# A change to a kernel

A Trainium2 kernel in Tile. Each change is traced through the code before it is run; then its result is given, and at the end why.

## The inputs

From the reference program:

~~~python
kernel_name = 'mk_adaln_ffn_d2_seqx_r8_82e8f0'
~~~

The reference program's inputs, by name, type and shape:

~~~text
x: float32 [8, 128, 512]
itok_B_0_7: int32 [8]
itok_B_3_7: int32 [8]
L0_cond_W: float32 [512, 512]
L0_cond_Wr: float32 [8, 512]
L0_cond_A: float32 [8, 16, 512]
L0_cond_B: float32 [8, 512, 16]
L0_ffn_qweight_gu: uint32 [64, 2752]
L0_ffn_qzeros_gu: uint32 [4, 344]
L0_ffn_scales_gu: float32 [4, 2752]
L0_ffn_g_idx_gu: int32 [512]
L0_ffn_qweight_down: uint32 [172, 512]
L0_ffn_qzeros_down: uint32 [10, 64]
L0_ffn_scales_down: float32 [10, 512]
L0_ffn_g_idx_down: int32 [1376]
L1_cond_weight: float32 [8, 512, 512]
L1_ffn_ln_w: float32 [512]
L1_ffn_gate_w: float32 [1792, 512]
L1_ffn_up_w: float32 [1792, 512]
L1_ffn_down_w: float32 [512, 1792]
~~~

## The kernel

This version passes the check below.

~~~python
from contextlib import ExitStack
import numpy as np
import concourse.bacc as bacc
import concourse.bass as bass
import concourse.tile as tile
from concourse import mybir
from concourse._compat import with_exitstack
from concourse.bass_utils import run_bass_kernel_spmd
from concourse.engine_type import EngineType
from concourse.masks import make_identity
F32 = mybir.dt.float32
F32R = mybir.dt.float32r
I32 = mybir.dt.int32
U32 = mybir.dt.uint32
U16 = mybir.dt.uint16
BF16 = mybir.dt.bfloat16
AF = mybir.ActivationFunctionType
ALU = mybir.AluOpType
P = 128
B, T, D = 8, 128, 512
NT = B * T
TB = 512
NTB = NT // TB
NWARM = 13
KC = D // P
E, R = 8, 16
LANG_BIAS = 5.0
SCALING = 2.0
RMS_EPS = 1e-5
INTER0 = 1376
NW = INTER0 // 8
NJ0 = 11
CH0 = [P] * 10 + [INTER0 - 10 * P]
NG_GU = 4
NG_D = 10
BLOCKS0 = [(0, 4), (4, 8), (8, 11)]
INTER1 = 1792
NJ1 = INTER1 // P
BLOCKS1 = [(0, 4), (4, 8), (8, 11), (11, 14)]
EPS = 2.0**-12
HSCALE = 1.0 - 2.0**-13
DSCALE = -EPS / (1.0 + EPS)
HLSCALE = -(1.0 + EPS) / EPS
FAR = 2.0**12
LEAST, MOST = 2.0**-60, 2.0**60
NGOOD = KC + NJ0 + 3 * (2 * NJ0 + KC)
def network(tc: tile.TileContext, a, out, by_groups, flag=None):
    with ExitStack() as ctx:
        network_in(ctx, tc, a, out, by_groups, flag)
def network_in(ctx, tc, a, out, by_groups, flag):
    nc = tc.nc
    const = ctx.enter_context(tc.tile_pool(name="const", bufs=1, side="left"))
    psum = ctx.enter_context(tc.tile_pool(name="psum", bufs=4, space=bass.MemoryType.PSUM))
    def pair(name):
        return psum.tile([P, 2, 512], F32, tag="ps", name=name)
    def bank(name):
        return pair(name)[:, 0, :]
    def banks_of(name, n):
        some = [pair(name) for _ in range(n // 2)]
        return [x[:, i, :] for x in some for i in range(2)]
    xT = const.tile([P, KC, NT], F32, name="xT")
    a3 = [const.tile([P, KC, NT], F32R, name=f"a{i}") for i in range(2)]
    cond_stack, h_stack, w1_stack, ad_stack = (ExitStack() for _ in range(4))
    cp = cond_stack.enter_context(tc.tile_pool(name="cond", bufs=1, side="right"))
    def behind(inst, other):
        info = mybir.DependencyInfo(mybir.DependencyClass.NoSync, mybir.DependencyReason.SCHED_ONLY)
        tc.add_manual_dep(inst.ins, other.ins.name, info, reason="order")
    queues = {"act": [], "dve": []}
    load = {"act": 0.0, "dve": 0.0}
    clock = [0.0]
    def charge(engine, us):
        load[engine] = max(load[engine], clock[0] - 0.3) + us
    def took(engine, n):
        return 0.1 + n / 1000 if engine == "act" else 0.15 + n / 950
    def queue(engine, name, us, fn, place=None, at=0.0):
        q = queues[engine]
        q.insert(len(q) if place is None else place, (name, us, at, fn))
    def run(engine, i):
        name, us, _, fn = queues[engine].pop(i)
        charge(engine, us)
        fn()
    def pump(slack=0.4):
        for engine, q in queues.items():
            while load[engine] < clock[0] + slack:
                now = max(load[engine], clock[0])
                ready = [i for i, task in enumerate(q) if task[2] <= now]
                if not ready:
                    break
                run(engine, ready[0])
    def flush(name):
        for engine in ("act", "dve", "act", "dve"):
            while any(task[0] == name for task in queues[engine]):
                run(engine, 0)
    def spent(n):
        clock[0] += 0.2326 * n
        pump(-0.6)
    def rescale(ps, by):
        n = ps.free_size()
        engine = min(load, key=lambda e: max(load[e], clock[0]) + took(e, n))
        charge(engine, took(engine, n))
        if engine == "act":
            nc.scalar.activation(ps, ps, AF.Copy, scale=by)
        else:
            nc.vector.tensor_scalar(ps, ps, by, None, ALU.mult)
    def queue_split(name, x, parts):
        n = x.free_size()
        hi, lo = parts[:2]
        def low():
            nc.vector.tensor_tensor(lo, x, hi.bitcast(F32), ALU.subtract)
            if len(parts) == 3:
                queue("dve", name, took("dve", n), diff, place=0)
        def diff():
            nc.vector.scalar_tensor_tensor(
                parts[2], lo.bitcast(F32), -1.0 / EPS, hi.bitcast(F32), ALU.mult, ALU.add
            )
        def high():
            nc.scalar.activation(hi, x, AF.Copy, scale=HSCALE)
            queue("dve", name, took("dve", n), low, place=0, at=load["act"] + 0.3)
        queue("act", name, took("act", n), high, place=0, at=clock[0] + 0.6)
    xsrc = a["xT"].rearrange("(c p) t -> p c t", p=P)
    wa = cp.tile([P, KC, E + E * R], F32, name="wa")
    wT = cp.tile([P, KC, D], F32, name="wT")
    bT = cp.tile([P, D], F32, name="bT")
    g_idx = const.tile([P, KC + NJ0], I32, name="g_idx")
    ids = const.tile([P, 2, B], I32, name="ids")
    shifts = const.tile([P, 2], U16, name="shifts")
    def load_x(c, tb):
        cols = slice(tb * TB, (tb + 1) * TB)
        (nc.sync, nc.scalar)[c % 2].dma_start(out=xT[:, c, cols], in_=xsrc[:, c, cols])
    nc.sync.dma_start(out=wa, in_=a["WA"])
    for c in (1, 0, 3, 2):
        load_x(c, 0)
    for half, eng in enumerate((nc.sync, nc.scalar)):
        cs = slice(2 * half, 2 * half + 2)
        eng.dma_start(out=wT[:, cs, :], in_=a["WT"][:, cs, :])
    nc.sync.dma_start(out=ids[:, 0, :], in_=a["ids0"].partition_broadcast(P))
    for c in (1, 0, 3, 2):
        load_x(c, 1)
    nc.scalar.dma_start(out=bT, in_=a["BT"])
    nc.sync.dma_start(out=shifts, in_=a["shifts"])
    nc.sync.dma_start(out=g_idx[:, :KC], in_=a["g_idx_gu"])
    nc.sync.dma_start(out=g_idx[:, KC:], in_=a["g_idx_d"])
    nc.sync.dma_start(out=ids[:, 1, :], in_=a["ids1"].partition_broadcast(P))
    ones = cp.tile([P, TB], BF16, name="ones")
    nc.vector.memset(ones, 1.0)
    idle = bank("idle")
    for _ in range(NWARM):
        nc.tensor.matmul(idle, lhsT=ones[:, :P], rhs=ones, start=True, stop=True)
    iota_p = const.tile([P, 1], I32, name="iota_p")
    nc.gpsimd.iota(iota_p, pattern=[[0, 1]], base=0, channel_multiplier=1)
    iota_e = const.tile([P, E], I32, name="iota_e")
    nc.gpsimd.iota(iota_e, pattern=[[1, E]], base=0, channel_multiplier=0)
    ident = const.tile([P, P], F32, name="ident")
    make_identity(nc, ident)
    eps = const.tile([P, 1], F32, name="eps")
    nc.gpsimd.memset(eps, RMS_EPS)
    ln_w = const.tile([P, KC], F32, name="ln_w")
    def in_range(dst, src, n, name):
        wrap = const.tile(list(src.shape), F32, name=f"wrap_{name}")
        nc.vector.tensor_scalar(wrap, src, 0.0, float(n), ALU.is_lt, ALU.mult)
        nc.vector.tensor_tensor(wrap, wrap, src, ALU.add)
        nc.vector.tensor_scalar(dst, wrap, 0.0, float(n - 1), ALU.max, ALU.min)
    idx = const.tile([P, KC + NJ0], I32, name="idx")
    row1 = const.tile([P, B], I32, name="row1")
    def indices():
        in_range(idx[:, :KC], g_idx[:, :KC], NG_GU, "gu")
        in_range(idx[:, KC:], g_idx[:, KC:], NG_D, "d")
        lora = const.tile([P, B], F32, name="lora")
        in_range(lora, ids[:, 1, :], E, "l1")
        nc.vector.scalar_tensor_tensor(
            row1, lora, float(P), iota_p.to_broadcast([P, B]), ALU.mult, ALU.add
        )
    def gather(dst, table, at):
        return nc.gpsimd.indirect_dma_start(
            out=dst,
            out_offset=None,
            in_=table,
            in_offset=bass.IndirectOffsetOnAxis(ap=at, axis=0),
        )
    ebc = iota_e[:, None, :].to_broadcast([P, TB // T, E])
    def experts(tb):
        got = []
        for i, ps in enumerate(banks_of("experts", TB // T // 2)):
            ps = ps[:, : 2 * (E + E * R)].rearrange("p (b n) -> p b n", b=2)
            for k in range(2):
                b = tb * (TB // T) + 2 * i + k
                for c in range(KC):
                    nc.tensor.matmul(
                        ps[:, k, :],
                        lhsT=xT[:, c, b * T : (b + 1) * T],
                        rhs=wa[:, c, :],
                        start=(c == 0),
                        stop=(c == KC - 1),
                    )
            got.append(ps)
        return got
    def gated(tb, banks):
        nb = TB // T
        ct = lambda shape, name, dt=F32: cp.tile(shape, dt, tag=name, bufs=2, name=name)
        logits = ct([P, nb, E], "logits")
        tok = ids[:, 0, tb * nb : (tb + 1) * nb, None]
        nc.vector.tensor_tensor(logits, tok.to_broadcast([P, nb, E]), ebc, ALU.is_equal)
        for i, ps in enumerate(banks):
            some = logits[:, 2 * i : 2 * i + 2, :]
            nc.vector.scalar_tensor_tensor(some, some, LANG_BIAS, ps[:, :, :E], ALU.mult, ALU.add)
        top = ct([P, nb, 8], "top")
        topi = ct([P, nb, 8], "topi", U32)
        for b in range(nb):
            nc.vector.max(top[:, b, :], logits[:, b, :])
            nc.vector.max_index(topi[:, b, :], top[:, b, :], logits[:, b, :])
        w = ct([P, 2, nb, 1], "w")
        dif = ct([P, nb, 1], "dif")
        ex = ct([P, nb, 1], "ex")
        nc.vector.tensor_tensor(dif, top[:, :, 1:2], top[:, :, 0:1], ALU.subtract)
        nc.scalar.activation(ex, dif, AF.Exp)
        nc.vector.tensor_scalar(dif, ex, 1.0, None, ALU.add)
        nc.vector.reciprocal(dif, dif)
        nc.vector.tensor_scalar(w[:, 0], dif, SCALING, None, ALU.mult)
        nc.vector.tensor_tensor(w[:, 1], w[:, 0], ex, ALU.mult)
        gates = ct([P, nb, E], "gates")
        second = ct([P, nb, E], "second")
        for n, g in enumerate((gates, second)):
            nc.vector.tensor_tensor(g, topi[:, :, n : n + 1].to_broadcast([P, nb, E]), ebc, ALU.is_equal)
            nc.vector.tensor_tensor(g, g, w[:, n].to_broadcast([P, nb, E]), ALU.mult)
        nc.vector.tensor_tensor(gates, gates, second, ALU.add)
        hg = ct([P, nb, E * R], "hg")
        for i, ps in enumerate(banks):
            some = slice(2 * i, 2 * i + 2)
            nc.vector.tensor_tensor(
                hg[:, some, :].rearrange("p b (e r) -> p b e r", e=E),
                ps[:, :, E:].rearrange("p b (e r) -> p b e r", e=E),
                gates[:, some, :, None].to_broadcast([P, 2, E, R]),
                ALU.mult,
            )
        return hg
    def base_of(tb):
        got = banks_of("base", KC)
        for m in range(KC):
            for c in range(KC):
                nc.tensor.matmul(
                    got[m],
                    lhsT=wT[:, c, m * P : (m + 1) * P],
                    rhs=xT[:, c, tb * TB : (tb + 1) * TB],
                    start=(c == 0),
                    stop=False,
                )
        return got
    def low_rank(base, hg):
        pg = bank("hgT")
        for i in range(TB // T):
            nc.tensor.transpose(pg[:, i * T : (i + 1) * T], hg[:, i, :], ident)
        hgT = cp.tile([P, TB], F32, tag="hgT", bufs=2, name="hgT_sb")
        nc.scalar.copy(hgT, pg)
        for m in range(KC):
            nc.tensor.matmul(
                base[m], lhsT=bT[:, m * P : (m + 1) * P], rhs=hgT, start=False, stop=True
            )
    def nibble(dst, src, s):
        nc.vector.tensor_scalar(dst, src, 4 * s, 15, ALU.logical_shift_right, ALU.bitwise_and)
    def own_nibble(dst, src, k):
        nc.vector.tensor_scalar(
            dst, src, shifts[: dst.shape[0], k // 10 : k // 10 + 1], 15,
            ALU.logical_shift_right, ALU.bitwise_and,
        )
    def zeros_gu(zq, qz, s, j0, j1):
        w = CH0[j0] // 8
        dst = zq.rearrange("p a j (s i) -> p a j s i", s=8)[:, :, :, s, :]
        src = qz[:, s // 4, :, 16 * j0 : 16 * j0 + (j1 - j0) * w]
        nibble(dst, src.rearrange("p a (j i) -> p a j i", i=w), s % 4)
    def zeros_d(zq, qz, r):
        nibble(zq[:, :, r * P : (r + 1) * P], qz, r)
    def differences(dst, wq, zq):
        nc.vector.scalar_tensor_tensor(dst, wq, 1.0, zq, ALU.subtract, ALU.subtract)
    def quantised(dst, wq, zq, n):
        differences(
            dst.rearrange("p c (h n) -> p (c h) n", n=n), wq.rearrange("p c (h n) -> p (c h) n", n=n), zq
        )
    def by_groups_of_scales():
        gu_stack = ExitStack()
        gup = gu_stack.enter_context(tc.tile_pool(name="gup", bufs=1, side="left"))
        sc = const.tile([P, 2 * NJ0, NG_GU], F32, name="sc")
        scd = const.tile([P, KC, NG_D], F32, name="scd")
        qz = gup.tile([P, 2, 2 * KC, NW], U16, name="qz")
        qws, qwds, wqs, dqs, zqs, wds, h2 = {}, {}, {}, {}, {}, {}, {}
        def load_qw(j0, j1):
            n0, n1 = 2 * P * j0, 2 * P * j0 + 2 * sum(CH0[j0:j1])
            t = gup.tile([P, KC, 4 * P], U16, tag="qw", bufs=2, name="qw")
            nc.sync.dma_start(out=t[:, :, : n1 - n0], in_=a["qw_gu"][:, :, n0:n1])
            for j in range(j0, j1):
                at = 2 * P * (j - j0)
                qws[j] = t[:, :, at : at + 2 * CH0[j]]
        pairs0 = [(j, min(j + 2, NJ0)) for j in range(0, NJ0, 2)]
        load_qw(*pairs0[0])
        nc.sync.dma_start(
            out=qz.rearrange("p h a w -> p (h a w)"), in_=a["qzb_gu"].partition_broadcast(P)
        )
        load_qw(*pairs0[1])
        nc.sync.dma_start(out=sc, in_=a["sc_gu_T"])
        nc.sync.dma_start(out=scd, in_=a["sc_d_T"])
        nc.sync.dma_start(out=ln_w, in_=a["ln_w"])
        qzd = gup.tile([P, NJ0, P], U16, name="qzd")
        nc.sync.dma_start(
            out=qzd.rearrange("p k n -> p (k n)"), in_=a["qzb_d"].partition_broadcast(P)
        )
        def queue_zeros(j0, j1, name):
            w = CH0[j0]
            zq = gup.tile([P, 2 * KC, j1 - j0, w], U16, tag="zq", bufs=2, name="zq")
            for j in range(j0, j1):
                zqs[j] = zq[:, :, j - j0, :]
            for s in range(8):
                queue("dve", name, 0.1 + 0.06 * (j1 - j0), lambda s=s: zeros_gu(zq, qz, s, j0, j1))
        def queue_weights(j, name):
            n = CH0[j]
            wq = gup.tile([P, KC, 2 * n], U16, tag="wq", bufs=2, name="wq")
            dq = gup.tile([P, KC, 2 * n], F32R, tag="dq", bufs=4, name="dq")
            dqs[j] = dq.rearrange("p c (h n) -> p c h n", n=n)
            queue("dve", name, 0.4, lambda: own_nibble(wq, qws[j], 0))
            for c in range(0, KC, 2):
                cs = slice(c, c + 2)
                zs = slice(2 * c, 2 * c + 4)
                queue(
                    "dve", name, 0.68,
                    lambda cs=cs, zs=zs: quantised(dq[:, cs], wq[:, cs], zqs[j][:, zs], n),
                )
        def load_down(k0, k1):
            qwds[k0] = gup.tile([P, k1 - k0, D], U16, tag="qwd", bufs=2, name="qwd")
            nc.sync.dma_start(out=qwds[k0], in_=a["qw_d"][:, k0:k1, :])
        def queue_down(k0, k1, name):
            nk = k1 - k0
            wq = gup.tile([P, nk, D], U16, tag="wqd", bufs=1, name="wqd")
            zq = gup.tile([P, nk, D], U16, tag="zqd", bufs=1, name="zqd")
            tail = k1 == NJ0
            whole = nk - 1 if tail else nk
            queue("dve", name, 0.18 * nk, lambda: own_nibble(wq[:, :whole], qwds[k0][:, :whole], 0))
            if tail:
                n = CH0[-1]
                queue("dve", name, 0.2, lambda: own_nibble(wq[:n, whole], qwds[k0][:n, whole], 10))
            for r in range(4):
                queue("dve", name, 0.35, lambda r=r: zeros_d(zq, qzd[:, k0:k1, :], r))
            for k in range(k0, k1):
                wds[k] = hp.tile([P, D], F32R, tag="wd", bufs=4, name="wd")
                n = CH0[k]
                queue(
                    "dve", name, 0.7,
                    lambda k=k, n=n: differences(wds[k][:n], wq[:n, k - k0], zq[:n, k - k0]),
                )
        ratio = const.tile([P, 2 * NJ0, NG_GU - 1], F32, name="ratio")
        ratio_d = const.tile([P, KC, NG_D - 1], F32, name="ratio_d")
        def ratios():
            for r, s in ((ratio, sc), (ratio_d, scd)):
                nc.vector.tensor_tensor(r, s[:, :, 1:], s[:, :, 1:], ALU.mult)
                nc.vector.tensor_scalar(r, r, LEAST**2, None, ALU.is_lt)
                nc.vector.tensor_tensor(r, r, s[:, :, 1:], ALU.add)
                nc.vector.reciprocal(r, r)
                nc.vector.tensor_tensor(r, r, s[:, :, :-1], ALU.mult)
        def gu_products(ps, j, half, c, tb):
            for i in range(2):
                nc.tensor.matmul(
                    ps,
                    lhsT=dqs[j][:, c, half, :],
                    rhs=a3[i][:, c, tb * TB : (tb + 1) * TB],
                    start=(c == 0 and i == 0),
                    stop=(i == 1),
                    skip_group_check=(c > 0),
                )
            spent(2)
        def gu_final(ps, j, half, sl, h, width):
            n = CH0[j]
            s = sc[:n, 2 * j + half, NG_GU - 1 :]
            if half == 0:
                charge("act", took("act", width))
                last_silu[0] = nc.scalar.activation(sl, ps, AF.Silu, scale=s)
            else:
                charge("dve", took("dve", width))
                nc.vector.scalar_tensor_tensor(h, ps, s, sl, ALU.mult, ALU.mult)
        def h_tiles(j):
            n = CH0[j]
            sl = gup.tile([P, 2, TB], F32, tag="sl", bufs=2, name="sl")[:n]
            h = gup.tile([P, 2, TB], F32, tag="h", bufs=2, name="h")[:n]
            h2[j] = [hp.tile([P, 2, TB], F32R, tag=f"h{i}", bufs=4, name=f"h{i}")[:n] for i in range(2)]
            return sl, h
        def gate_up_pair(j0, j1):
            sums = {(j, half): pair(("gate", "up")[half])[: CH0[j]] for j in (j0, j1) for half in range(2)}
            tiles = {j: h_tiles(j) for j in (j0, j1)}
            for c in range(KC):
                for (j, half), ps in sums.items():
                    for tb in range(NTB):
                        gu_products(ps[:, tb], j, half, c, tb)
                    if c < KC - 1:
                        rescale(ps, ratio[: CH0[j], 2 * j + half, c : c + 1])
                    else:
                        sl, h = tiles[j]
                        gu_final(ps, j, half, sl, h, 1024)
                        if half == 1:
                            queue_split(f"h{j}", h, h2[j])
                    pump()
        def gate_up_one(j):
            sums = [pair(name)[: CH0[j]] for name in ("gate", "up")]
            sl, h = h_tiles(j)
            for c in range(KC):
                for tb in range(NTB):
                    for half, ps in enumerate(sums):
                        gu_products(ps[:, tb], j, half, c, tb)
                        if c < KC - 1:
                            rescale(ps[:, tb], ratio[: CH0[j], 2 * j + half, c : c + 1])
                        else:
                            gu_final(ps[:, tb], j, half, sl[:, tb], h[:, tb], TB)
                            if half == 1:
                                queue_split(f"h{j}", h[:, tb], [x[:, tb] for x in h2[j]])
                        pump()
        def down(k0, k1):
            sums = [pair("down") for _ in range(KC)]
            last = k1 == NJ0
            for k in range(k0, k1):
                n = CH0[k]
                ends = k == k1 - 1
                group = min(k, NG_D - 1)
                def one(m, tb):
                    for i in range(2):
                        nc.tensor.matmul(
                            sums[m][:, tb],
                            lhsT=wds[k][:n, m * P : (m + 1) * P],
                            rhs=h2[k][i][:, tb],
                            start=(k == k0 and i == 0),
                            stop=(i == 1),
                            skip_group_check=(k > k0),
                        )
                    spent(2)
                def final(x, m, ps):
                    charge("dve", took("dve", ps.free_size()))
                    nc.vector.scalar_tensor_tensor(x, ps, scd[:, m, group : group + 1], x, ALU.mult, ALU.add)
                if last and ends:
                    for tb in range(NTB):
                        for m in range(KC):
                            one(m, tb)
                            final(xT[:, m, tb * TB : (tb + 1) * TB], m, sums[m][:, tb])
                            pump()
                    continue
                for m in range(KC):
                    for tb in range(NTB):
                        one(m, tb)
                    if ends:
                        final(xT[:, m, :].rearrange("p (b t) -> p b t", b=2), m, sums[m])
                    elif min(k + 1, NG_D - 1) > group:
                        rescale(sums[m], ratio_d[:, m, k : k + 1])
                    pump()
        def split_condition(tb, base):
            cols = slice(tb * TB, (tb + 1) * TB)
            for m in range(KC):
                hi, lo = (x[:, m, cols] for x in a3)
                nc.scalar.activation(hi, base[m], AF.Copy, scale=HSCALE)
                nc.vector.tensor_tensor(lo, base[m], hi.bitcast(F32), ALU.subtract)
        def verdict():
            want = const.tile([P, KC + NJ0], I32, name="want")
            nc.gpsimd.iota(want[:, :KC], pattern=[[1, KC]], base=0, channel_multiplier=0)
            nc.gpsimd.iota(want[:, KC : KC + NG_D], pattern=[[1, NG_D]], base=0, channel_multiplier=0)
            nc.gpsimd.iota(want[:, KC + NG_D :], pattern=[[0, 1]], base=NG_D - 1, channel_multiplier=0)
            good = const.tile([P, NGOOD], F32, name="good")
            nc.vector.tensor_tensor(good[:, : KC + NJ0], idx, want, ALU.is_equal)
            ns = 2 * NJ0 + KC
            ends = {}
            for name, op in (("least", ALU.min), ("most", ALU.max)):
                t = ends[name] = const.tile([P, ns], F32, name=name)
                for part, s in ((t[:, : 2 * NJ0], sc), (t[:, 2 * NJ0 :], scd)):
                    nc.vector.tensor_reduce(part, s, mybir.AxisListType.X, op, apply_absolute_value=True)
            got = [good[:, KC + NJ0 + i * ns : KC + NJ0 + (i + 1) * ns] for i in range(3)]
            nc.vector.scalar_tensor_tensor(got[0], ends["least"], FAR, ends["most"], ALU.mult, ALU.is_ge)
            nc.vector.tensor_scalar(got[1], ends["least"], LEAST, None, ALU.is_ge)
            nc.vector.tensor_scalar(got[2], ends["most"], MOST, None, ALU.is_le)
            count = const.tile([P, 2], F32, name="count")
            nc.vector.memset(count, 1.0)
            nc.vector.tensor_reduce(count[:, 1:2], good, mybir.AxisListType.X, ALU.add)
            return count
        with tc.manual_schedule(engines={EngineType.PE, EngineType.DVE, EngineType.Activation}):
            hg0 = gated(0, experts(0))
            base0 = base_of(0)
            queue_zeros(0, 4, "zeros")
            for j in range(2):
                queue_weights(j, f"w{j}")
            flush("w1")
            experts1 = experts(1)
            low_rank(base0, hg0)
            hg1 = gated(1, experts1)
            split_condition(0, base0)
            base1 = base_of(1)
            indices()
            ratios()
            count = verdict()
            low_rank(base1, hg1)
            split_condition(1, base1)
            met = bank("met")[:1, :1]
            nc.tensor.matmul(met, lhsT=count[:, 0:1], rhs=count[:, 1:2], start=True, stop=True)
            nc.vector.tensor_scalar(flag[:1], met, float(NGOOD * P), None, ALU.is_lt)
            cond_stack.close()
            first_w1()
            hp = h_stack.enter_context(tc.tile_pool(name="h0", bufs=1, side="right"))
            load_down(*BLOCKS0[0])
            load_down(*BLOCKS0[1])
            for p, (j0, j1) in enumerate(pairs0):
                if p + 2 < len(pairs0):
                    load_qw(*pairs0[p + 2])
                for j in range(j0, j1):
                    flush(f"w{j}")
                if j0 in (0, 4):
                    queue_zeros(j0 + 4, min(j0 + 8, NJ0 - 1), "zeros")
                if j0 == 8:
                    queue_zeros(10, 11, "zeros")
                block = next(((k0, k1) for k0, k1 in BLOCKS0 if k1 == j1 or k1 == j1 + 1), None)
                if block is not None and j1 - j0 == 2:
                    queue_down(*block, f"d{block[0]}")
                for j in range(j1, min(j1 + 2, NJ0)):
                    queue_weights(j, f"w{j}")
                if j1 - j0 == 2:
                    gate_up_pair(j0, j1 - 1)
                else:
                    gate_up_one(j0)
                for k0, k1 in BLOCKS0:
                    if k1 != j1:
                        continue
                    for k in range(k0, k1):
                        flush(f"h{k}")
                    flush(f"d{k0}")
                    if k0 == 0:
                        load_down(*BLOCKS0[2])
                    if k1 < NJ0:
                        down(k0, k1)
            gu_stack.close()
            open_l1()
            down(*BLOCKS0[-1])
    def in_float32():
        gp_stack = ExitStack()
        gp = gp_stack.enter_context(tc.tile_pool(name="gp", bufs=1, side="left"))
        ax = gp.tile([P, KC, NT], F32, name="ax")
        for tb in range(NTB):
            hg = gated(tb, experts(tb))
            base = base_of(tb)
            low_rank(base, hg)
            for m in range(KC):
                nc.scalar.copy(ax[:, m, tb * TB : (tb + 1) * TB], base[m])
        indices()
        cond_stack.close()
        h0 = h_stack.enter_context(tc.tile_pool(name="h0", bufs=1, side="right")).tile([P, NJ0, NT], F32, name="h0")
        sg = gp.tile([P, KC, 2 * INTER0], F32, name="sg")
        qz = gp.tile([P, 2, 2 * KC, NW], U16, name="qz")
        for c in range(KC):
            gather(sg[:, c, :], a["sc_gu"], idx[:, c : c + 1])
            for h in range(2):
                some = qz[:, h, 2 * c : 2 * c + 2, :].rearrange("p a w -> p (a w)")
                gather(some, a[f"qz_gu{h}"], idx[:, c : c + 1])
        for j in range(NJ0):
            n = CH0[j]
            cols = slice(2 * P * j, 2 * P * j + 2 * n)
            qw, wq = (gp.tile([P, KC, 2 * n], U16, tag=x, bufs=2, name=x) for x in ("qw", "wq"))
            zq = gp.tile([P, 2 * KC, 1, n], U16, tag="zq", bufs=2, name="zq")
            w = gp.tile([P, KC, 2 * n], F32, tag="w", bufs=2, name="w")
            nc.sync.dma_start(out=qw, in_=a["qw_gu"][:, :, cols])
            own_nibble(wq, qw, 0)
            for s in range(8):
                zeros_gu(zq, qz, s, j, j + 1)
            quantised(w, wq, zq[:, :, 0, :], n)
            nc.vector.tensor_tensor(w, w, sg[:, :, cols], ALU.mult)
            for tb in range(NTB):
                sums = []
                for half in range(2):
                    sums.append(bank(("gate", "up")[half])[:n])
                    for c in range(KC):
                        nc.tensor.matmul(
                            sums[half],
                            lhsT=w[:, c, half * n : (half + 1) * n],
                            rhs=ax[:, c, tb * TB : (tb + 1) * TB],
                            start=(c == 0),
                            stop=(c == KC - 1),
                        )
                t = gp.tile([P, TB], F32, tag="t", bufs=2, name="t")[:n]
                last_silu[0] = nc.scalar.activation(t, sums[0], AF.Silu)
                nc.vector.tensor_tensor(h0[:n, j, tb * TB : (tb + 1) * TB], sums[1], t, ALU.mult)
        gp_stack.close()
        with tc.tile_pool(name="gd", bufs=1, side="left") as gd:
            wd = gd.tile([P, NJ0, D], F32, name="wd")
            qzd = gd.tile([P, NJ0, P], U16, name="qzd")
            qwd = gd.tile([P, NJ0, D], U16, name="qwd")
            nc.sync.dma_start(out=qwd, in_=a["qw_d"])
            for k in range(NJ0):
                n = CH0[k]
                at = idx[:, KC + k : KC + k + 1]
                gather(wd[:, k, :], a["sc_d"], at)
                gather(qzd[:, k, :], a["qz_d"], at)
                wq, zq = (gd.tile([P, 1, D], U16, tag=x, bufs=2, name=x) for x in ("wq", "zq"))
                dq = gd.tile([P, D], F32, tag="dq", bufs=2, name="dq")
                own_nibble(wq[:n, 0], qwd[:n, k], k)
                for r in range(4):
                    zeros_d(zq[:n], qzd[:n, k : k + 1, :], r)
                differences(dq[:n], wq[:n, 0], zq[:n, 0])
                nc.vector.tensor_tensor(wd[:n, k, :], wd[:n, k, :], dq[:n], ALU.mult)
            for tb in range(NTB):
                cols = slice(tb * TB, (tb + 1) * TB)
                for m in range(KC):
                    ps = bank("down0")
                    for k in range(NJ0):
                        nc.tensor.matmul(
                            ps,
                            lhsT=wd[: CH0[k], k, m * P : (m + 1) * P],
                            rhs=h0[: CH0[k], k, cols],
                            start=(k == 0),
                            stop=(k == NJ0 - 1),
                        )
                    nc.vector.tensor_tensor(xT[:, m, cols], xT[:, m, cols], ps, ALU.add)
        h_stack.close()
        nc.sync.dma_start(out=ln_w, in_=a["ln_w"])
        first_w1()
        open_l1()
    w3, w1s, wgus, pools = {}, {}, {}, {}
    last_silu = [None]
    def load_w1(b):
        w1s[b] = pools["w1"].tile([P, KC * D], F32, tag="w1", bufs=3, name="w1")
        gather(w1s[b], a["w1"], row1[:, b : b + 1])
    def load_wgu(j):
        wgus[j] = pools["l1"].tile([P, KC, 2 * P], F32, tag="wgu", bufs=2, name="wgu")
        nc.sync.dma_start(out=wgus[j], in_=a["wgu1"][j])
    def weights(parts, raw, name=None, soon=True, at=0.0):
        hi, lo, di = parts
        n = raw.free_size()
        def high():
            nc.scalar.activation(hi, raw, AF.Copy, scale=HSCALE)
        def scaled():
            nc.scalar.activation(raw, raw, AF.Copy, scale=1.0 / EPS)
            if name is not None:
                for i, fn in enumerate((low, diff)):
                    queue("dve", name, took("dve", n), fn, place=i if soon else None, at=load["act"] + 0.3)
        def low():
            nc.vector.scalar_tensor_tensor(lo, hi.bitcast(F32), -1.0 / EPS, raw, ALU.mult, ALU.add)
        def diff():
            nc.vector.tensor_tensor(di, hi.bitcast(F32), lo.bitcast(F32), ALU.subtract)
        if name is None:
            for fn in (high, scaled, low, diff):
                fn()
        else:
            for i, fn in enumerate((high, scaled)):
                queue("act", name, took("act", n), fn, place=i if soon else None, at=at)
    def prepare(j, name=None):
        w3[j] = [
            pools["l1"].tile([P, KC, 2 * P], F32R, tag=f"w{i}", bufs=2, name=f"w{i}") for i in range(3)
        ]
        weights(w3[j], wgus.pop(j), name)
    def first_w1():
        pools["w1"] = w1_stack.enter_context(tc.tile_pool(name="w1", bufs=1, side="right"))
        for b in range(3):
            load_w1(b)
    def open_l1():
        pools["l1"] = ctx.enter_context(tc.tile_pool(name="l1", bufs=1, side="left"))
        pools["ad"] = ad_stack.enter_context(tc.tile_pool(name="ad", bufs=1, side="left"))
        a3.append(pools["l1"].tile([P, KC, NT], F32R, name="a2"))
        for j in range(2):
            load_wgu(j)
    if by_groups:
        by_groups_of_scales()
    else:
        in_float32()
    h_stack.close()
    root = const.tile([P, 1], F32, name="root")
    behind(nc.scalar.activation(root, eps, AF.Sqrt), last_silu[0])
    for j in range(2):
        prepare(j)
        load_wgu(j + 2)
    l1, ad = pools["l1"], pools["ad"]
    last_root = [None]
    def adapt(b):
        ps = bank("adapt")
        wt = w1s.pop(b)
        for c in range(KC):
            nc.tensor.matmul(
                ps,
                lhsT=xT[:, c, b * T : (b + 1) * T],
                rhs=wt[:, c * D : (c + 1) * D],
                start=(c == 0),
                stop=(c == KC - 1),
            )
        sq = ad.tile([P, D], F32, tag="t0", bufs=2, name="sq")
        ss = ad.tile([P, 1], F32, tag="ss", bufs=3, name="ss")
        nc.scalar.activation(sq, ps, AF.Square, accum_out=ss)
        last_root[0] = nc.scalar.activation(ss, ss, AF.Sqrt, bias=eps, scale=1.0 / D)
        nc.vector.reciprocal(ss, ss)
        nx = ad.tile([P, D], F32, tag="t1", bufs=2, name="nx")
        nc.vector.tensor_scalar(nx, ps, ss, None, ALU.mult)
        return nx
    def normed(b, nx):
        pt = bank("nxT")
        for c in range(KC):
            nc.tensor.transpose(pt[:, c * T : (c + 1) * T], nx[:, c * P : (c + 1) * P], ident)
        raw = ad.tile([P, KC, T], F32, tag="raw", bufs=2, name="raw")
        nc.vector.tensor_tensor(
            raw,
            pt.rearrange("p (c t) -> p c t", c=KC),
            ln_w[:, :, None].to_broadcast([P, KC, T]),
            ALU.mult,
        )
        hi, lo, di = (x[:, :, b * T : (b + 1) * T] for x in a3)
        nc.scalar.activation(hi, raw, AF.Copy, scale=HSCALE)
        nc.vector.tensor_tensor(lo, raw, hi.bitcast(F32), ALU.subtract)
        nc.vector.scalar_tensor_tensor(
            di, lo.bitcast(F32), -1.0 / EPS, hi.bitcast(F32), ALU.mult, ALU.add
        )
    prev = None
    for b in range(B):
        nx = adapt(b)
        if b + 3 < B:
            load_w1(b + 3)
        if prev is not None:
            normed(b - 1, prev)
        prev = nx
    behind(nc.scalar.activation(root, root, AF.Silu), last_root[0])
    w1_stack.close()
    f1 = ctx.enter_context(tc.tile_pool(name="f1", bufs=1, side="right"))
    load["act"] = load["dve"] = clock[0]
    d3, h3 = {}, {}
    def gu_sums(ps, j, half, tb, which):
        for i in which:
            for c in range(KC):
                nc.tensor.matmul(
                    ps,
                    lhsT=w3[j][i][:, c, half * P : (half + 1) * P],
                    rhs=a3[i][:, c, tb * TB : (tb + 1) * TB],
                    start=(i == 2 and c == 0),
                    stop=(c == KC - 1 and i != 0),
                    skip_group_check=(i != 2),
                )
        spent(KC * len(which))
    def gu_done(ps, half, sl, h):
        n = ps.free_size()
        if half == 0:
            charge("act", took("act", n))
            nc.scalar.activation(sl, ps, AF.Silu, scale=1.0 + EPS)
        else:
            charge("dve", took("dve", n))
            nc.vector.scalar_tensor_tensor(h, ps, 1.0 + EPS, sl, ALU.mult, ALU.mult)
    def begin_chunk(j):
        sums = [pair(name) for name in ("gate", "up")]
        sl, h = (f1.tile([P, 2, TB], F32, tag=x, bufs=2, name=x) for x in ("sl", "h"))
        h3[j] = [f1.tile([P, 2, TB], F32R, tag=f"h{i}", bufs=4, name=f"h{i}") for i in range(3)]
        return j, sums, sl, h
    def gate_up(chunk, tbs=slice(0, NTB), between=None):
        j, sums, sl, h = chunk
        for which in ((2,), (0, 1)):
            for half in range(2):
                for tb in range(tbs.start, tbs.stop):
                    gu_sums(sums[half][:, tb], j, half, tb, which)
                if which == (2,):
                    rescale(sums[half][:, tbs], DSCALE)
                else:
                    gu_done(sums[half][:, tbs], half, sl[:, tbs], h[:, tbs])
                pump()
            if between is not None:
                between()
                between = None
        if tbs.stop == NTB:
            queue_split(f"h{j}", h, h3[j])
    def load_down(j0, j1):
        raws = {}
        for k0 in range(j0, j1, 2):
            k1 = min(k0 + 2, j1)
            raws[k0, k1] = fd.tile([P, 2, D], F32, tag="wd", bufs=2, name="wd1")[:, : k1 - k0]
            nc.sync.dma_start(out=raws[k0, k1], in_=a["wd1"][:, k0:k1, :])
        return raws
    def prepare_down(raws):
        for (k0, k1), raw in raws.items():
            t = [fd.tile([P, 2, D], F32R, tag=f"d{i}", bufs=2, name=f"d{i}")[:, : k1 - k0] for i in range(3)]
            for k in range(k0, k1):
                d3[k] = [x[:, k - k0] for x in t]
            weights(t, raw, "down", soon=False, at=clock[0] + 8.0)
    def down(j0, j1):
        sums = [pair("down") for _ in range(KC)]
        last = j1 == NJ1
        def one(m, tb, j, which):
            for i in which:
                nc.tensor.matmul(
                    sums[m][:, tb],
                    lhsT=d3[j][i][:, m * P : (m + 1) * P],
                    rhs=h3[j][i][:, tb],
                    start=(i == 0 and j == j0),
                    stop=(j == j1 - 1 and i != 0),
                    skip_group_check=(i == 2),
                )
            spent(len(which))
        def done(m, x, ps):
            charge("dve", took("dve", ps.free_size()))
            nc.vector.scalar_tensor_tensor(x, ps, -EPS, x, ALU.mult, ALU.add)
        for js in (range(j0, j1 - 1), range(j1 - 1, j1)):
            for m in range(KC):
                for tb in range(NTB):
                    for j in js:
                        one(m, tb, j, (0, 1))
                if j1 - 1 in js:
                    rescale(sums[m], HLSCALE)
                pump()
        halves = [slice(0, 1), slice(1, 2)] if last else [slice(0, 2)]
        for tbs in halves:
            for m in range(KC):
                for tb in range(tbs.start, tbs.stop):
                    for j in range(j0, j1):
                        one(m, tb, j, (2,))
                x = xT[:, m, :].rearrange("p (b t) -> p b t", b=NTB)[:, tbs]
                done(m, x, sums[m][:, tbs])
                if last:
                    cols = slice(tbs.start * TB, tbs.stop * TB)
                    eng = (nc.scalar, nc.sync)[m % 2]
                    eng.dma_start(out=out[m * P : (m + 1) * P, cols], in_=xT[:, m, cols])
                pump()
    with tc.manual_schedule(engines={EngineType.PE, EngineType.DVE, EngineType.Activation}):
        for j0, j1 in BLOCKS1:
            for j in range(j0, j1):
                if j > 0 and j + 1 < NJ1:
                    prepare(j + 1, f"w{j + 1}")
                    if j + 3 < NJ1:
                        load_wgu(j + 3)
                flush(f"w{j}")
                if j == 0:
                    two = [begin_chunk(i) for i in range(2)]
                    first, second = slice(0, 1), slice(1, 2)
                    gate_up(two[0], first, between=lambda: normed(B - 1, prev))
                    ad_stack.close()
                    fd = ctx.enter_context(tc.tile_pool(name="fd", bufs=1, side="left"))
                    gate_up(two[1], first)
                    gate_up(two[0], second)
                    gate_up(two[1], second)
                elif j > 1:
                    flush(f"h{j - 2}")
                    gate_up(begin_chunk(j))
                if j == max(j0, 1):
                    prepare_down(load_down(j0, j1))
            flush("down")
            for j in range(j0, j1):
                flush(f"h{j}")
            down(j0, j1)
@with_exitstack
def adaln_ffn_kernel(ctx: ExitStack, tc: tile.TileContext, a, out):
    nc = tc.nc
    outer = ctx.enter_context(tc.tile_pool(name="outer", bufs=1, side="left"))
    flag = outer.tile([P, 1], I32, name="flag")
    network(tc, a, out, True, flag)
    again = nc.values_load(flag[:1, :], min_val=0, max_val=1)
    with tc.If(again > 0, preferred_fallthrough_block=False, name="again"):
        network(tc, a, out, False)
def hidden_order(w, axis):
    return by_nibbles(w, axis, [16] * KC)
def by_nibbles(w, axis, words):
    w = np.moveaxis(np.asarray(w), axis, 0)
    parts, at = [], 0
    for n in words:
        part = w[at : at + 8 * n]
        parts.append(part.reshape(n, 8, *w.shape[1:]).swapaxes(0, 1).reshape(part.shape))
        at += 8 * n
    return np.moveaxis(np.concatenate(parts), 0, axis)
def x_order(w, axis):
    w = np.moveaxis(np.asarray(w), axis, 0)
    rest = w.shape[1:]
    w = np.moveaxis(w.reshape(64, 2, 4, *rest), (2, 1), (0, 1)).reshape(D, *rest)
    return np.moveaxis(w, 0, axis)
def x_order_undone(w):
    return np.moveaxis(w.reshape(4, 2, 64, -1), (0, 1), (2, 1)).reshape(D, -1)
def pairs(w):
    w = np.ascontiguousarray(w).astype("<u4").view("<u2")
    return w.reshape(w.shape[0], -1, 2).transpose(0, 2, 1)
def inner_order(w, axis):
    return by_nibbles(w, axis, [n // 8 for n in CH0])
def by_partition(qw, words):
    halves = pairs(qw)
    chunks_, at = [], 0
    for n in words:
        part = np.concatenate([halves[at : at + n, s // 4] for s in range(8)])
        chunks_.append(np.pad(part, ((0, P - len(part)), (0, 0)), mode="edge"))
        at += n
    return np.stack(chunks_, axis=1)
def by_output(s):
    s = np.pad(s, ((0, 0), (0, -s.shape[1] % P)), mode="edge")
    return s.reshape(len(s), -1, P).transpose(2, 1, 0)
def gate_up_order(w):
    n = w.shape[0]
    gate, up = (inner_order(h, 1) for h in (w[:, :INTER0], w[:, INTER0:]))
    cols = []
    for j, width in enumerate(CH0):
        cols += [gate[:, P * j : P * j + width], up[:, P * j : P * j + width]]
    return np.concatenate(cols, axis=1).reshape(n, 2 * INTER0)
def chunks(w):
    return w.reshape(-1, P, w.shape[1]).transpose(1, 0, 2)
def laid_out(i):
    sc = gate_up_order(i["L0_ffn_scales_gu"])
    sc_halves = [inner_order(h, 1) for h in (i["L0_ffn_scales_gu"][:, :INTER0], i["L0_ffn_scales_gu"][:, INTER0:])]
    sc_d = x_order(i["L0_ffn_scales_down"], 1)
    qz = pairs(i["L0_ffn_qzeros_gu"])
    qz_d = np.ascontiguousarray(pairs(i["L0_ffn_qzeros_down"])).reshape(NG_D, P)
    g_d = np.pad(inner_order(i["L0_ffn_g_idx_down"], 0), (0, P - CH0[10]), mode="edge")
    gate, up = (i[k].reshape(NJ1, P, KC, P).transpose(0, 3, 2, 1) for k in ("L1_ffn_gate_w", "L1_ffn_up_w"))
    p = np.arange(P)
    d = {
        "xT": x_order(i["x"].reshape(NT, D), 1).T,
        "ids0": i["itok_B_0_7"],
        "ids1": i["itok_B_3_7"],
        "WT": chunks(x_order(hidden_order(i["L0_cond_W"], 0), 1).T),
        "WA": chunks(
            x_order(np.concatenate([i["L0_cond_Wr"], i["L0_cond_A"].reshape(E * R, D)]), 1).T
        ),
        "BT": hidden_order(i["L0_cond_B"], 1).transpose(0, 2, 1).reshape(E * R, D),
        "shifts": np.stack([4 * (p // 16 % 4), 4 * (p // 12 % 4)], axis=1).astype(np.uint16),
        "qw_gu": by_partition(gate_up_order(i["L0_ffn_qweight_gu"]), [16] * KC),
        "qz_gu0": qz[:, 0],
        "qz_gu1": qz[:, 1],
        "qzb_gu": qz.transpose(1, 0, 2).reshape(-1),
        "sc_gu": sc,
        "sc_gu_T": np.stack([by_output(h) for h in sc_halves], axis=2).reshape(P, 2 * NJ0, NG_GU),
        "g_idx_gu": hidden_order(i["L0_ffn_g_idx_gu"], 0).reshape(KC, P).T,
        "qw_d": by_partition(x_order(i["L0_ffn_qweight_down"], 1), [n // 8 for n in CH0]),
        "qz_d": qz_d,
        "qzb_d": np.concatenate([qz_d, qz_d[-1:]]).reshape(-1),
        "sc_d": sc_d,
        "sc_d_T": by_output(sc_d),
        "g_idx_d": g_d.reshape(NJ0, P).T,
        "w1": x_order(i["L1_cond_weight"], 2).transpose(0, 2, 1).reshape(E, KC, P, D).transpose(0, 2, 1, 3).reshape(E * P, KC * D),
        "ln_w": i["L1_ffn_ln_w"].reshape(KC, P).T,
        "wgu1": np.stack([gate, up], axis=3).reshape(NJ1, P, KC, 2 * P),
        "wd1": chunks(x_order(i["L1_ffn_down_w"], 0).T),
    }
    return {k: np.ascontiguousarray(v) for k, v in d.items()}
def kernel(**inputs):
    laid = laid_out({k: np.asarray(v) for k, v in inputs.items()})
    nc = bacc.Bacc("TRN2", target_bir_lowering=False, num_devices=1)
    arrays, aps = {}, {}
    for name, v in laid.items():
        arrays[f"in_{name}"] = v
        aps[name] = nc.dram_tensor(
            f"in_{name}", v.shape, mybir.dt.from_np(v.dtype), kind="ExternalInput"
        ).ap()
    out = nc.dram_tensor("out_0", (D, NT), F32, kind="ExternalOutput").ap()
    with tile.TileContext(nc) as tc:
        adaln_ffn_kernel(tc, aps, out)
    r = run_bass_kernel_spmd(nc, [arrays], core_ids=[0])
    got = np.asarray(r.results[0]["out_0"])
    return np.ascontiguousarray(x_order_undone(got).reshape(D, B, T).transpose(1, 2, 0))
~~~

## The check

Each version is built for the chip and then run in the instruction-level simulator with its race detector on. The run must end, and the outputs must be finite and agree with the reference within bounds. A version can fail by a data race, a semaphore race, a deadlock, NaN or inf, wrong values, a read of memory that it has not written, or a refusal by the build. The simulator fills memory that was never written with NaN and refuses most reads of bytes that still belong to an earlier tile. Tile gives a tile its slot at its first write; tiles of one tag take their slots in the order in which the code first writes them, while other ready work may be reordered; a deadlock over slots is found when the kernel is built. The race detector takes semaphore waits and drains, with what follows from them, as order. Queue order serves between TensorE's matmuls and transposes, except in the row-tile case below; on another engine it does not order a compute instruction's write after an earlier compute instruction's read, whatever the distance. It also counts as data races, when nothing orders them, two engines on one PSUM bank and 32-partition quadrant, reads included; two matmuls from different row tiles of one tiling mode into one bank and quadrant; and two Pool instructions in which different Q7 cores both read or both write the same 16 partitions, the cores being counted from each operand's start partition. A wait on an engine's compute instruction covers its earlier compute instructions. Most reads of SBUF or PSUM bytes last written under another tensor's name are refused, padding included.

## Change 1, to the kernel above

~~~diff
--- before.py
+++ after.py
@@ -41,6 +41,7 @@
 HSCALE = 1.0 - 2.0**-13
 DSCALE = -EPS / (1.0 + EPS)
 HLSCALE = -(1.0 + EPS) / EPS
+OVER = 0.5
 FAR = 2.0**12
 LEAST, MOST = 2.0**-60, 2.0**60
 NGOOD = KC + NJ0 + 3 * (2 * NJ0 + KC)
@@ -75,25 +76,26 @@
     def queue(engine, name, us, fn, place=None, at=0.0):
         q = queues[engine]
         q.insert(len(q) if place is None else place, (name, us, at, fn))
-    def run(engine, i):
+    def run(engine, i, base=None):
         name, us, _, fn = queues[engine].pop(i)
-        charge(engine, us)
+        load[engine] = max(load[engine], clock[0] - 0.3 if base is None else base) + us
         fn()
-    def pump(slack=0.4):
+    def pump(base, limit):
         for engine, q in queues.items():
-            while load[engine] < clock[0] + slack:
-                now = max(load[engine], clock[0])
+            while True:
+                now = max(load[engine], base)
                 ready = [i for i, task in enumerate(q) if task[2] <= now]
-                if not ready:
+                if not ready or now + q[ready[0]][1] > limit:
                     break
-                run(engine, ready[0])
+                run(engine, ready[0], base)
     def flush(name):
         for engine in ("act", "dve", "act", "dve"):
             while any(task[0] == name for task in queues[engine]):
                 run(engine, 0)
     def spent(n):
+        base = clock[0]
         clock[0] += 0.2326 * n
-        pump(-0.6)
+        pump(base, clock[0] + OVER)
     def rescale(ps, by):
         n = ps.free_size()
         engine = min(load, key=lambda e: max(load[e], clock[0]) + took(e, n))
@@ -393,7 +395,6 @@
                         gu_final(ps, j, half, sl, h, 1024)
                         if half == 1:
                             queue_split(f"h{j}", h, h2[j])
-                    pump()
         def gate_up_one(j):
             sums = [pair(name)[: CH0[j]] for name in ("gate", "up")]
             sl, h = h_tiles(j)
@@ -407,7 +408,6 @@
                             gu_final(ps[:, tb], j, half, sl[:, tb], h[:, tb], TB)
                             if half == 1:
                                 queue_split(f"h{j}", h[:, tb], [x[:, tb] for x in h2[j]])
-                        pump()
         def down(k0, k1):
             sums = [pair("down") for _ in range(KC)]
             last = k1 == NJ0
@@ -434,7 +434,6 @@
                         for m in range(KC):
                             one(m, tb)
                             final(xT[:, m, tb * TB : (tb + 1) * TB], m, sums[m][:, tb])
-                            pump()
                     continue
                 for m in range(KC):
                     for tb in range(NTB):
@@ -443,7 +442,6 @@
                         final(xT[:, m, :].rearrange("p (b t) -> p b t", b=2), m, sums[m])
                     elif min(k + 1, NG_D - 1) > group:
                         rescale(sums[m], ratio_d[:, m, k : k + 1])
-                    pump()
         def split_condition(tb, base):
             cols = slice(tb * TB, (tb + 1) * TB)
             for m in range(KC):
@@ -639,7 +637,7 @@
                 queue("act", name, took("act", n), fn, place=i if soon else None, at=at)
     def prepare(j, name=None):
         w3[j] = [
-            pools["l1"].tile([P, KC, 2 * P], F32R, tag=f"w{i}", bufs=2, name=f"w{i}") for i in range(3)
+            pools["l1"].tile([P, KC, 2 * P], F32R, tag=f"w{i}", bufs=3, name=f"w{i}") for i in range(3)
         ]
         weights(w3[j], wgus.pop(j), name)
     def first_w1():
@@ -748,7 +746,6 @@
                     rescale(sums[half][:, tbs], DSCALE)
                 else:
                     gu_done(sums[half][:, tbs], half, sl[:, tbs], h[:, tbs])
-                pump()
             if between is not None:
                 between()
                 between = None
@@ -791,7 +788,6 @@
                         one(m, tb, j, (0, 1))
                 if j1 - 1 in js:
                     rescale(sums[m], HLSCALE)
-                pump()
         halves = [slice(0, 1), slice(1, 2)] if last else [slice(0, 2)]
         for tbs in halves:
             for m in range(KC):
@@ -804,7 +800,6 @@
                     cols = slice(tbs.start * TB, tbs.stop * TB)
                     eng = (nc.scalar, nc.sync)[m % 2]
                     eng.dma_start(out=out[m * P : (m + 1) * P, cols], in_=xT[:, m, cols])
-                pump()
     with tc.manual_schedule(engines={EngineType.PE, EngineType.DVE, EngineType.Activation}):
         for j0, j1 in BLOCKS1:
             for j in range(j0, j1):
~~~

### Trace

1. The hunks in order.
 - `OVER = 0.5` is new, a module constant.
 - `run` takes `base` and charges `load` from it. `pump(base, limit)` replaces `pump(slack)`, and a task now needs `now + q[ready[0]][1] <= limit`. `spent` records `base = clock[0]`, advances the clock and calls `pump(base, clock[0] + OVER)`. These touch the two host-side queues, so they set the trace order on ACT and DVE.
 - The bare `pump()` calls go from `gate_up_pair`, `gate_up_one` and the two branches of layer 0's `down`, which cover PSUM tag "ps" and the tiles h, sl, dq, wd.
 - `prepare`: tags w0, w1, w2 of pool l1 go from `bufs=2` to `bufs=3`.
 - The bare `pump()` calls go from layer 1's `gate_up` and from both loops of layer 1's `down`.

2. Names and signatures. Does a call of `pump` with the old signature remain? The listed hunks take the calls in `gate_up_pair`, `gate_up_one`, `down` (two), `gate_up` and the second `down` (two). The only other call is in `spent`, which passes both arguments. `flush` calls `run(engine, 0)`, where `base` defaults to None and gives the old charge. The `base` inside `spent` is a local and does not meet `base` in `low_rank`. This closes.

3. Space, from the bufs hunk. Each w tile is 4·256·4 = 4096 B per partition, so growth is 3·4096 = 12288 B. The fullest moment is layer 1 with f1 and fd open.
 - const: xT 16384, a0 and a1 32768. The small tiles, padded to 32 B, are g_idx 64, ids 64, shifts 32, iota_p 32, iota_e 32, ident 512, eps 32, ln_w 32, wraps 128, idx 64, row1 32, lora 32, sc 352, scd 160, ratio 288, ratio_d 160, want 64, good 384, least and most 256, count 32, root 32, making 2784. Together 51936; with `flag` 51968.
 - l1: wgu 8192, w0 to w2 36864, a2 16384, making 61440.
 - f1: sl 8192, h 8192, h0 to h2 49152, making 65536.
 - fd: wd 8192, d0 to d2 24576, making 32768.
 
 The total is 211712 B. The Trainium skill's SBUF page gives about 208 KiB usable, about 212,800 B, so about 1,100 B remain. It fits, narrowly. Earlier, l1 with ad (12384), w1 (24576) and h0 (40960) is 191328 B and fits as well. The fallback network has fewer const tiles.

4. Order inside a queue. Can the new pump run a dependent task before its source? It still takes `ready[0]`, the first task with `task[2] <= now`. Layer 0's zeros, own_nibble and quantised tasks all have `at=0.0`, so they keep their order. `high` and `scaled` share one `at`, and so do the `low` and `diff` of `weights`. In `queue_split`, `low` enters only when `high` runs. No task overtakes its source.

5. What can run at all? In layer 0 every `spent` is `spent(2)`. Then clock = base + 0.4652 and limit = base + 0.9652. As `now >= base`, a task fits only if its us is at most 0.9652. The DVE tasks of weights are 0.4 and 0.68, zeros at most 0.34, and the down tasks 0.7, 0.35, 0.2 and 0.18·nk (at most 0.72). All of those can fit.

6. `queue_split` in `gate_up_pair`. `x` is the whole `h`, `[P, 2, TB]`, so `free_size()` is 1024. `high` is queued on act with us = 0.1 + 1.024 = 1.124. That exceeds 0.9652, so no `spent(2)` ever runs it, however idle ACT is. `low`, us = 0.15 + 1.078 = 1.228, is not even queued until `high` runs. In the old code `while load[engine] < clock[0] + slack` started a task whatever its length. Is there another place that runs it in time?

7. First trip by hand, p = 0, pair (0, 1). `h_tiles(0)` and `h_tiles(1)` make two tiles of tag "h", `bufs=2`. At c = 3, half 1, `gu_final` writes `h` of j = 0 with a DVE `scalar_tensor_tensor`, and `queue_split("h0", ...)` inserts `high`. The same follows for j = 1. Both slots of "h" are now taken. The act queue holds `high` of h1 and of h0, and neither fits a pump.

8. Between the pairs. At p = 0, j1 = 2 is no block end, so no `flush(f"h{k}")` runs. At p = 1, `flush("w2")` and `flush("w3")` run first. On act the loop condition `any(task[0] == name ...)` is false, since act holds only h tasks, so nothing is popped. On dve it pops zeros and weights only. Then `queue_down(0, 4)` and `queue_weights` for 4 and 5 add only dve tasks.

9. Second trip, `gate_up_pair(2, 3)`. New "h" tiles for j = 2 and 3 are made. Sixteen groups of two `gu_products` pass, each with limit base + 0.9652, and `high` of h0 remains in the queue. At c = 3, j = 2, half 1, `nc.vector.scalar_tensor_tensor(h, ps, s, sl, ...)` is traced and is the first write of the third "h" tile. It needs the slot of h(0) or h(1). Slot release waits for all accessors of the tile: for h(0) these include, besides its write, `high` on ACT and `nc.vector.tensor_tensor(lo, x, ...)` on DVE.

10. Where do those two stand? They are traced by `flush("h0")`, after `gate_up_pair(2, 3)` returns, when `k1 == j1 == 4`. The section is `tc.manual_schedule(engines={PE, DVE, Activation})`, so DVE follows trace order. The write of h(2) waits for a release that needs `low` of h(0) or h(1), and both `low`s stand later on the same DVE stream. This is a cycle. It does not depend on measured times, since `clock` and `load` are host-side arithmetic.

11. Could the other tile free a slot? h(1) is in the same state: its `high` is also 1.124 and is flushed only in the same loop. Could `sl` block first? Its readers are the DVE stt instructions of pair 0, already traced, so the `sl` writes pass. The PSUM pairs of p = 0 are read by `gu_final` and are released too.

12. Remaining places. The w bufs change only loosens slots. `gate_up_one` splits halves of 512: act 0.612 and dve 0.689 fit. Layer 1's h tile reuse is guarded by `flush(f"h{j - 2}")`, and its `down` follows `flush("down")` and the h flushes. `dq` with four buffers and `wd` with four follow reads already traced by `gate_up_pair` and `down`. These places hold.

13. Weighing. Space fits by about 1,100 B, a small residual risk of a refusal. The slot cycle on tag "h" at pair (2, 3) is certain from the arithmetic 1.124 > 0.9652, and it is met when the build schedules the slots. The forecast is a deadlock found at build.

Verdict before the run: it deadlocks (chance of passing: 4 in 100).

### Result

The version deadlocked.

~~~text
DeadlockException: Deadlock detected!
Tile w1_1347 (needed by I-1350, InstDMACopy from kernel.py::176) is waiting for a slot of tag 'w1' (without tag= or offset=, a tile's tag is its name) of pool 'w1' (bufs=3); all of that tag's slots are held by w1_386, w1_390, w1_394.
Tile h_535 (needed by I-625, InstTensorScalarPtr from kernel.py::377) is waiting for a slot of tag 'h' (without tag= or offset=, a tile's tag is its name) of pool 'gup' (bufs=2); all of that tag's slots are held by h_417, h_421.
Tile qw_844 (needed by I-845, InstDMACopy from kernel.py::290) is waiting for a slot of tag 'qw' (without tag= or offset=, a tile's tag is its name) of pool 'gup' (bufs=2); all of that tag's slots are held by qw_516, qw_731.
If the tiles on a line above must be live at the same time, raise bufs= for their tag or give some of them another tag.
  line 928, in kernel: with tile.TileContext(nc) as tc:
~~~

## Trying a fix

Steps 6 to 10 found it: `h_535`, for j = 2, needs a slot of tag `h`, and `h_417` and `h_421`, of j = 0 and 1, hold both. The `w1` and `qw` lines follow from it. `h_tiles`, common to pairs and `gate_up_one(10)`, must flush the splits of j - 2.

~~~diff
--- before.py
+++ after.py
@@ -377,4 +377,5 @@
                 nc.vector.scalar_tensor_tensor(h, ps, s, sl, ALU.mult, ALU.mult)
         def h_tiles(j):
+            flush(f"h{j - 2}")
             n = CH0[j]
             sl = gup.tile([P, 2, TB], F32, tag="sl", bufs=2, name="sl")[:n]
~~~

The flush traces `high` and `low` of h0 and h1 before pair (2, 3), of h4 and h5 before (6, 7), and of h8 before chunk 10, so each new h finds a slot. The h2 tiles they write reuse slots whose readers in `down` are already traced. Space stays narrow: the trace leaves only about 1,100 B. Layer 1 keeps its own flushes. Passing is likely. Chance of passing: 86 in 100.

The patched version passed the check.

The pass confirms that issuing the splits in `h_tiles` breaks the slot cycle, and that the tiles fit with `bufs=3`; the patched version was not run on a chip. The patch cures the fault. It leaves the pump as change 1 made it. The splits of chunks 0, 1, 4, 5 and 8, and that of chunk 9 on ACT, are traced as the next tiles are made, outside the `limit` test, which none of them could meet. The same flush mends pair (6, 7) and chunk 10, but no run tested those places alone.

## Why change 1 failed

A slot is released only after all accessors of its tile, a rule that comes from Tile. Under `manual_schedule` an accessor traced later on the same listed engine cannot run first. Before the change `while load[engine] < clock[0] + slack` had no length test, so a ready task of any length could start, and the bare `pump()` calls gave further chances.

On a chip. The build stops while the instructions are being ordered, so no program exists and nothing reaches a chip.

The trace in hindsight. The forecast of the trace was right. Steps 5 to 10 decided it and hold, but for a count in step 9: sixteen is the number of groups in the whole trip, and fourteen of them stand before the first write of `h` for j = 2. The message names the tag, the pool and `bufs=2`. As to step 3's space doubt, the patched version keeps `bufs=3` in `prepare` and passes, so the tiles fit. Step 12 tests only whether the splits of `gate_up_one` fit the limit; its first `h` write would have waited too, for the unissued splits of chunks 8 and 9. Its claim that layer 1 holds was not reached by the failing build, and agrees with the pass of the patched version, which leaves layer 1 as the change made it.

To carry over. When a scheduler of queued work gains a length limit, compare each task's cost with the largest window its callers give. For any task that never fits, or that may be held up behind one in its queue, check that it is issued before the code writes the tile that needs its slot, wherever the task, or something it depends on, would otherwise stand behind that write on an in-order engine.
